# A change to a kernel

A Trainium2 kernel in raw Bass. Each change is traced through the code before it is run; then its result is given, and at the end why.

## The inputs

The reference program's inputs, by name, type and shape:

~~~text
x: float32 [12500, 256]
src: int32 [212500]
dst: int32 [212500]
L0_gnn_W_gcn: float32 [256, 64]
L0_gnn_b_gcn: float32 [64]
L0_gnn_g0: float32 [64]
L0_gnn_beta0: float32 [64]
L0_gnn_W1: float32 [64, 256]
L0_gnn_a_src1: float32 [4, 64]
L0_gnn_a_dst1: float32 [4, 64]
L0_gnn_b1: float32 [256]
L0_gnn_g1: float32 [256]
L0_gnn_beta1: float32 [256]
L0_gnn_W2: float32 [256, 256]
L0_gnn_a_src2: float32 [4, 64]
L0_gnn_a_dst2: float32 [4, 64]
L0_gnn_b2: float32 [256]
L0_gnn_g2: float32 [256]
L0_gnn_beta2: float32 [256]
L0_ffn_gamma: float32 [256]
L0_ffn_beta: float32 [256]
L0_ffn_Wr: float32 [256, 8]
L0_ffn_br: float32 [8]
L0_ffn_W1: float32 [8, 256, 512]
L0_ffn_b1: float32 [8, 512]
L0_ffn_W2: float32 [8, 512, 256]
L0_ffn_b2: float32 [8, 256]
~~~

## The kernel

This version passes the check below. Parts that the changes do not touch are left out, as marked.

~~~python
from contextlib import ExitStack
import concourse.bass as bass
from concourse import mybir
P = 128
F32 = mybir.dt.float32
BF16 = mybir.dt.bfloat16
I32 = mybir.dt.int32
U32 = mybir.dt.uint32
ALU = mybir.AluOpType
ACT = mybir.ActivationFunctionType
AX = mybir.AxisListType.X
MAX = bass.bass_isa.ReduceOp.max
HEADS, HID = 4, 64
FEAT = HEADS * HID
# ... lines 15 to 18 left out
RING = 4
# ... lines 20 to 24 left out
    def __init__(self, eng, sem, start=0):
        self.eng, self.sem, self.start, self.n = eng, sem, start, 0
# ... lines 27 to 30 left out
def pace(eng, n, steps, ring=2):
# ... lines 32 to 48 left out
class Mem:
    taken = []
    def __init__(self, nc, ctx, stage=""):
        self.nc, self.ctx, self.stage = nc, ctx, stage
    def sb(self, name, shape, dt=F32):
        return self.ctx.enter_context(self.nc.sbuf_tensor(self.stage + name, shape, dt))
    def ps(self, name, shape=(P, 512), dt=F32):
        return self.ctx.enter_context(self.nc.psum_tensor(self.stage + name, list(shape), dt))
    def sem(self, name):
        handle = self.nc.alloc_semaphore(name=name)
        Mem.taken.append(handle)
        return handle
# ... lines 61 to 65 left out
class Shapes:
    def __init__(self, n, e, experts, hidden):
        self.N, self.E = n, e
        self.NW = -(-n // P)
        self.TAIL = n - (self.NW - 1) * P
        self.NWP = -(-(self.NW + 1) // 4) * 4
        self.NG = -(-e // GE)
        self.LAST = e - (self.NG - 1) * GE
        self.NT = -(-self.NG // P)
        self.GT = self.NG // self.NT
        self.WB = next(b for b in (14, 7, 4, 2) if self.NW % b == 0)
# ... lines 77 to 83 stand in the diff
def wait(eng, sem, count):
    if not isinstance(count, int) or count > 0:
        eng.wait_ge(sem, count)
def spread_of(dve, link, st, mean, var):
    link(dve.tensor_tensor(var, st[:, :, 1], st[:, :, 4], ALU.subtract))
    link(dve.tensor_tensor(mean, st[:, :, 1], st[:, :, 4], ALU.add))
    link(dve.tensor_scalar(mean, mean, 0.5, None, ALU.mult))
    link(dve.scalar_tensor_tensor(out=var, in0=var, scalar=0.25, in1=var, op0=ALU.mult, op1=ALU.mult))
    link(dve.scalar_tensor_tensor(out=var, in0=st[:, :, 2], scalar=1.0 / FEAT, in1=var, op0=ALU.mult,
                                  op1=ALU.add))
    link(dve.scalar_tensor_tensor(out=var, in0=st[:, :, 5], scalar=1.0 / FEAT, in1=var, op0=ALU.mult,
                                  op1=ALU.add))
def one(n):
    return bass.ds(n, 1)
def at1(t, n):
    return t[:, bass.ds(n, 1), :].squeeze(1)
def build_constants(nc, M, K, S):
# ... lines 101 to 106 left out
    part = M.sb("part", [P, 1])
    eps = M.sb("eps", [P, 1])
    real = M.sb("real", [P, 1])
    K.update(ident=ident, ones=ones, zeros=zeros, count=count, part=part, eps=eps, real=real)
    filled, counted = M.sem("const_filled"), M.sem("const_counted")
    with nc.Block() as block:
        @block.gpsimd
        def _(pool):
            pool.memset(ident[:, :], 0.0).then_inc(filled, 1)
            pool.wait_ge(filled, 1)
            pool.affine_select(out=ident[:, :], in_=ident[:, :], compare_op=ALU.not_equal, fill=1.0, base=0,
                               pattern=[[-1, P]], channel_multiplier=1)
            pool.iota(count_i[:, :], pattern=[[1, P]], base=0, channel_multiplier=0)
            pool.iota(part_i[:, :], pattern=[[1, 1]], base=0, channel_multiplier=1).then_inc(counted, 1)
        @block.vector
        def _(dve):
            dve.memset(ones[:, :], 1.0)
            dve.memset(zeros[:, :], 0.0)
            dve.memset(eps[:, :], EPS)
            dve.wait_ge(counted, 1)
            dve.tensor_copy(count[:, :], count_i[:, :])
            dve.tensor_copy(part[:, :], part_i[:, :]).then_inc(counted, 1)
            dve.wait_ge(counted, 2)
            dve.tensor_scalar(real[:, :], part[:, :], float(S.TAIL), None, ALU.is_lt)
def build_edge_tables(nc, M, K, S, src, dst, mod_rows):
    N, E, NG, NT, GT, LAST = S.N, S.E, S.NG, S.NT, S.GT, S.LAST
# ... lines 133 to 140 left out
    K.update(src_t=src_t, mod_t=mod_t, win_t=win_t, first_w=first_w, in_first=in_first, in_next=in_next,
             spread_ok=spread_ok, lead_w=lw)
    loaded_d, loaded_s, filled = M.sem("edge_dst_loaded"), M.sem("edge_src_loaded"), M.sem("edge_filled")
    step, rows_ready, padded = M.sem("edge_step"), M.sem("edge_rows_ready"), M.sem("edge_padded")
    stored, turned, taken = M.sem("edge_mod_stored"), M.sem("edge_turned"), M.sem("edge_taken")
    spread_max, spread_in = M.sem("edge_spread_max"), M.sem("edge_spread_in")
    with ExitStack() as scope:
        T = Mem(nc, scope)
# ... lines 149 to 170 left out
        def rows(x, t, full):
            return x[t * GT * GE:(t * GT + full) * GE].rearrange("(g e) -> g e", e=GE)
        @nc_block(nc)
        def _(block):
            @block.sync
            def _(sp):
                for raw, x, got in ((raw_d, dst, loaded_d), (raw_s, src, loaded_s)):
                    if raw is raw_s:
                        sp.wait_ge(filled, 1)
                    for t in range(NT):
                        full = GT if t < NT - 1 else GT - 1
                        if full:
                            sp.dma_start(raw[0:full, t, :], rows(x, t, full)).then_inc(got, 16)
# ... lines 184 to 189 left out
                for t in range(NT):
                    sp.dma_start(mod_rows[t * GT:(t + 1) * GT, :], b_mod[:, t, :]).then_inc(stored, 16)
                if LAST < GE:
                    sp.dma_start(f_mod[GT - 1:GT, NT - 1, LAST:GE], nowhere[0:1, LAST:GE]).then_inc(padded, 16)
                sp.wait_ge(stored, 16 * NT)
            @block.gpsimd
            def _(pool):
                pool.memset(raw_s[:, NT - 1, :], 0).then_inc(filled, 1)
                pool.wait_ge(spread_in, 1)
                pool.partition_all_reduce(widest[:, :], wide[:, :], GT, MAX).then_inc(spread_max, 1)
            @block.vector
            def _(dve):
# ... lines 202 to 224 left out
                dve.tensor_scalar(spread1[:, :], widest[0:1, :], float(P - 1), None, ALU.is_le).then_inc(rows_ready, 1)
# ... lines 226 to 228 left out
                for t in range(NT):
                    g = slice(t * GT, (t + 1) * GT)
                    for f, out in ((f_src, src_t), (f_win, win_t), (f_mod, mod_t)):
                        dve.wait_ge(turned, n + 1)
# ... lines 233 to 235 left out
                    dve.wait_ge(turned, n + 1)
                    lo, hi = turn[n % 2][:, 0:GT], turn[n % 2][:, P:P + GT]
                    dve.tensor_copy(first_w[:, g], lo)
                    dve.tensor_scalar(in_first[:, g], hi, K["part"][:, 0:1], None, ALU.is_le)
                    dve.tensor_scalar(in_next[:, g], hi, K["part"][:, 0:1], None, ALU.is_gt).then_inc(taken, 1)
# ... lines 241 to 271 left out
def build_any_degrees(nc, M, K, S):
    NG, NW = S.NG, S.NW
    ok = K["spread_ok"]
    built, used, done, step = M.sem("deg_built"), M.sem("deg_used"), M.sem("deg_done"), M.sem("deg_step")
    Q = 4 * CH
    with ExitStack() as scope:
        T = Mem(nc, scope)
# ... lines 279 to 282 left out
        hot_w = T.sb("hot_w", [P, 2, Q, NW], BF16)
# ... lines 284 to 286 left out
        def _(block):
            @block.vector
            def _(dve):
                def program(dve):
# ... lines 291 to 295 left out
                    def hots(i, b):
                        t = 2 * i + b
                        at = bass.ds(t * Q, Q)
# ... lines 299 to 327 left out
def build_gcn_input(nc, M, K, S, x, W_gcn, mod_rows):
    N, NW, NWP, TAIL, WB, NB, NG = S.N, S.NW, S.NWP, S.TAIL, S.WB, S.NB, S.NG
    EIGHT = 8
    NO = NG // EIGHT
    feat = K["feat"]
# ... lines 333 to 337 left out
    staged, turned, copied = M.sem("gi_staged"), M.sem("gi_turned"), M.sem("gi_copied")
    product, placed = M.sem("gi_product"), M.sem("gi_placed")
    with ExitStack() as scope:
        T = Mem(nc, scope)
# ... lines 342 to 346 left out
        stage = T.sb("gi_stage", [P, 2, FEAT])
# ... lines 348 to 353 left out
        def _(block):
            @block.sync
            def _(sp):
# ... lines 357 to 363 left out
                def spread(i, c):
                    o = 2 * i + c
                    wait(sp, counted, EIGHT * (o - 1))
                    rows = mod_rows[bass.ds(o * EIGHT, EIGHT), :].rearrange("(a g) e -> a (g e)", a=1)
# ... lines 368 to 402 left out
                        dve.tensor_scalar(equal[:, q, :], mods[:, c % 2, q, :], K["part"][:, 0:1], 0.0,
                                          ALU.is_equal, ALU.add,
                                          accum_out=K["tally"][:, one(EIGHT * o + q)]).then_inc(counted, 1)
# ... lines 406 to 414 left out
            def _(act):
                act.wait_ge(step, 6)
                act.activation(std[:, :], var[:, :], ACT.Sqrt, bias=K["eps"][:, 0:1]).then_inc(rooted, 1)
                def copy(i, c):
                    w, slot = 2 * i + c, c % 2
                    act.wait_ge(turned, w + 1)
                    wait(act, product, w - 1)
                    act.copy(xt[:, slot, :], ps_t[slot][:, 0:FEAT]).then_inc(copied, 1)
                pace(act, NW, [(copy, 0)])
            @block.tensor
            def _(pe):
                pe.wait_ge(w_in, 16)
                linear(pe, K, S, 2, stage, ps_t, xt, ps_o, wg, HID, staged, turned, copied, product, placed)
def build_fast_degrees(nc, M, K, S):
    NG, NW, NT, GT = S.NG, S.NW, S.NT, S.GT
    ok, tally = K["spread_ok"], K["tally"]
    names = "masked window_known turned taken done".split()
    masked, windows, turned, taken, done = [M.sem("fd_" + n) for n in names]
    with ExitStack() as scope:
        T = Mem(nc, scope, "fd_")
        share = T.sb("share", [P, 2, NG])
        at = T.sb("at", [GT, NT, 2, NW])
        next_w = T.sb("next_w", [GT, NT])
        rows = T.sb("rows", [GT, NT, 2, P])
# ... lines 439 to 477 left out
def build_gcn_table(nc, M, K, S, table):
    NW, WB, NB = S.NW, S.WB, S.NB
    feat = K["feat"]
    dinv = K["dinv"]
    step, rooted, placed, stored = [M.sem("gt_" + n) for n in "step rooted placed stored".split()]
    with nc.Block() as block:
        @block.vector
        def _(dve):
            link = Chain(dve, step)
            link(dve.tensor_scalar(K["deg"][:, :], K["deg"][:, :], 1.0, 1.0, ALU.add, ALU.max))
            dve.wait_ge(rooted, 1)
            link(dve.reciprocal(dinv[:, :], K["deg"][:, :]))
            for b in range(NB):
                v = feat[:, b * WB:(b + 1) * WB, 0:HID]
                dve.tensor_tensor(v, v, dinv[:, b * WB:(b + 1) * WB].unsqueeze(2).to_broadcast([P, WB, HID]),
                                  ALU.mult).then_inc(placed, 1)
        @block.scalar
        def _(act):
            act.wait_ge(step, 1)
            act.activation(K["deg"][:, :], K["deg"][:, :], ACT.Sqrt).then_inc(rooted, 1)
        @block.sync
        def _(sp):
            for b in range(NB):
                sp.wait_ge(placed, b + 1)
                rows = table[b * WB * P:(b + 1) * WB * P, :].rearrange("(w p) f -> p w f", p=P)
                sp.dma_start(rows, feat[:, b * WB:(b + 1) * WB, 0:HID]).then_inc(stored, 16)
            sp.wait_ge(stored, 16 * NB)
# ... lines 505 to 521 left out
def edge_buffers(T, width, gat):
    B = dict(idx=T.sb("idx", [P, RING, CH], I32), rows=T.sb("rows", [P, RING, CH, width]),
             hot=T.sb("hot", [P, RING, CH, P]), ps_sum=[T.ps(f"ps_sum{i}") for i in range(2)])
    if gat:
        B.update(mod=T.sb("mod", [P, RING, GE], BF16), hot_t=T.sb("hot_t", [P, RING, GE], BF16),
                 tab=T.sb("tab", [P, RING, 2, 24], BF16), near=T.sb("near", [P, 2, CH, 2 * HEADS]),
                 logit=T.sb("logit", [P, 2, CH, HEADS]), msg=T.sb("msg", [P, 2, CH, ROW]),
                 ps_near=[T.ps(f"ps_near{i}") for i in range(2)])
    return B
def fast_edges(L, M, K, S, B, table, mod_rows, width, gat):
    NG = S.NG
    feat = K["feat"]
    idx_staged, begun = M.sem(L + "idx_staged"), M.sem(L + "begun")
    rows_in = [M.sem(f"{L}rows_in{j}") for j in range(RING)]
    hot_built, summed, added = M.sem(L + "hot_built"), M.sem(L + "summed"), M.sem(L + "added")
# ... lines 537 to 541 left out
    def gather(pool):
        def group(i, c):
            g = RING * i + c
            pool.wait_ge(idx_staged, g + 1)
            wait(pool, rows_used, g - 3)
            pool.sem_inc(begun, 1)
            for k in range(CH):
                pool.indirect_dma_start(B["rows"][:, c, k, :], None, table,
                                        bass.IndirectOffsetOnAxis(ap=B["idx"][:, c, k:k + 1], axis=0)
                                        ).then_inc(rows_in[c], 16)
        pace(pool, NG, [(group, 0)], RING)
# ... lines 553 to 558 left out
    def act_program(act):
        regs = [act.alloc_register(f"{L}act_w{j}") for j in range(RING)]
        def stage(i, c):
# ... lines 562 to 605 left out
    def dve_program(dve):
# ... lines 607 to 638 left out
            link(dve.tensor_tensor(logit, B["rows"][:, j, :, FEAT:ROW], near[:, :, 0:HEADS], ALU.add))
            link(dve.scalar_tensor_tensor(out=logit, in0=logit, scalar=SLOPE, in1=logit, op0=ALU.mult, op1=ALU.max))
            dve.tensor_tensor(logit, logit, near[:, :, HEADS:2 * HEADS], ALU.subtract).then_inc(logit_step, 1)
        def messages(i, c):
            j, g, b = c % RING, RING * i + c, c % 2
            dve.wait_ge(weighed, g + 1)
            rows = B["rows"][:, j, :, 0:FEAT].rearrange("p c (h f) -> p c h f", h=HEADS)
# ... lines 646 to 650 left out
    return dict(gather=gather, send_mods=send_mods, act=act_program, pe=pe_program, dve=dve_program)
# ... lines 652 to 654 left out
        G.update(relb=T.sb("relb", [P, CH, P]), hot_t=T.sb("hot_tf", [P, GE]), ps_rel=T.ps("ps_rel"),
                 ps_as=T.ps("ps_as"), asb=T.sb("asb", [P, CH, P]), top=T.sb("top", [P, 1]),
                 masked=T.sb("masked", [P, GE]))
    return G
def any_edges(L, M, K, S, B, G, table, width, gat, maxima=False):
    NG, NW = S.NG, S.NW
    feat = K["feat"]
    names = ("step", "rows_in", "spread", "looked", "weighed", "summed", "window", "begun")
    step, rows_in, spread, looked, weighed, summed, window, begun = [M.sem(L + "any_" + n) for n in names]
# ... lines 664 to 669 left out
    def gather(pool):
        def pair(w, g, n):
            pool.wait_ge(step, STEPS * n + 2)
            pool.sem_inc(begun, 1)
            for k in range(CH):
                pool.indirect_dma_start(B["rows"][:, 0, k, :], None, table,
                                        bass.IndirectOffsetOnAxis(ap=B["idx"][:, 0, k:k + 1], axis=0)
                                        ).then_inc(rows_in, 16)
        pairs(pool, pair)
# ... lines 679 to 684 left out
    def pe_program(pe):
        def row_of(ps, cols):
# ... lines 687 to 712 left out
    def dve_program(dve):
# ... lines 714 to 727 left out
        def sums(link, w, n):
            link(dve.tensor_tensor(B["hot"][:, 0, :, :], count, relc, ALU.is_equal))
            if gat:
# ... lines 731 to 737 left out
                link(dve.tensor_tensor(logit, B["rows"][:, 0, :, FEAT:ROW], near[:, :, 0:HEADS], ALU.add))
# ... lines 739 to 744 left out
                rows = B["rows"][:, 0, :, 0:FEAT].rearrange("p c (h f) -> p c h f", h=HEADS)
# ... lines 746 to 758 left out
                dve.tensor_copy(B["idx"][:, 0, :], at1(K["src_t"], g))
# ... lines 760 to 769 left out
    return dict(gather=gather, act=act_program, pe=pe_program, dve=dve_program)
def build_edges(nc, L, M, K, S, table, mod_rows, width, gat, flag):
    with ExitStack() as scope:
        T = Mem(nc, scope, L)
        B = edge_buffers(T, width, gat)
# ... lines 775 to 777 left out
        begun = M.sem(L + "self_messages")
# ... lines 779 to 787 left out
            def _(pool):
                either(pool, fast["gather"], slow["gather"])
            @block.scalar
            def _(act):
                either(act, fast["act"], slow["act"] if gat else None)
            @block.tensor
            def _(pe):
                either(pe, fast["pe"], slow["pe"])
            @block.vector
            def _(dve):
                if gat:
                    body = K["feat"][:, 0:S.NW, 0:FEAT].rearrange("p w (h f) -> p w h f", h=HEADS)
                    dve.tensor_tensor(body, body, K["feat"][:, 0:S.NW, FEAT:ROW].unsqueeze(3).to_broadcast(
                        [P, S.NW, HEADS, HID]), ALU.mult).then_inc(begun, 1)
                    dve.wait_ge(begun, 1)
                either(dve, fast["dve"], slow["dve"])
            if gat:
                @block.sync
                def _(sp):
                    either(sp, fast["send_mods"], None)
def build_attention(nc, L, M, K, S, table):
    NW, NWP, NG = S.NW, S.NWP, S.NG
    feat = K["feat"]
# ... lines 811 to 816 left out
        T = Mem(nc, scope, L + "att_")
# ... lines 818 to 825 left out
            def _(pool):
                pool.wait_ge(ranged, 1)
                pool.partition_all_reduce(all_[:, :], own[:, :], P, MAX).then_inc(all_max, 1)
            @block.vector
            def _(dve):
                link = Chain(dve, step)
                by_head = feat[:, 0:NW, FEAT:ROW].rearrange("p w h -> p h w")
                dve.tensor_reduce(own[:, 0:HEADS], by_head, AX, ALU.max)
                link(dve.tensor_reduce(least[:, :], by_head, AX, ALU.min))
                dve.tensor_scalar(own[:, HEADS:2 * HEADS], least[:, :], -1.0, None, ALU.mult).then_inc(ranged, 1)
                dve.wait_ge(all_max, 1)
                dve.tensor_copy(shift[:, :, :], all_[:, 0:HEADS].unsqueeze(1).to_broadcast([P, NWP, HEADS]))
                link(dve.tensor_tensor(span[:, :], all_[:, 0:HEADS], all_[:, HEADS:2 * HEADS], ALU.add))
                dve.tensor_copy(okf[:, 1:2], K["spread_ok"][:, :])
                link(dve.tensor_reduce(widest[:, :], span[:, :], AX, ALU.max))
                link(dve.tensor_scalar(okf[:, 0:1], widest[0:1, :], SAFE, None, ALU.is_le))
                dve.tensor_tensor(flag[:, :], okf[:, 0:1], okf[:, 1:2], ALU.mult)
    with ExitStack() as scope:
        T = Mem(nc, scope, L + "att_")
        B = dict(idx=T.sb("idx", [P, 1, CH], I32), rows=T.sb("rows", [P, 1, CH, ROW]))
        G = general_buffers(T, True)
        own_max = any_edges(L + "max_", M, K, S, B, G, table, ROW, True, maxima=True)
        begun = M.sem(L + "att_begun")
        with nc.Block() as block:
            @block.gpsimd
            def _(pool):
                when(pool, flag, False, own_max["gather"])
            @block.tensor
            def _(pe):
                when(pe, flag, False, own_max["pe"])
            @block.vector
            def _(dve):
                def program(dve):
                    dve.tensor_copy(shift[:, 0:NW, :], feat[:, 0:NW, FEAT:ROW]).then_inc(begun, 1)
                    dve.wait_ge(begun, 1)
                    own_max["dve"](dve)
                when(dve, flag, False, program)
    with ExitStack() as scope:
        T = Mem(nc, scope, L + "att_")
# ... lines 865 to 867 left out
        part = K["tab24"][:, :, :].rearrange("p w (v s) -> p w v s", s=3)
        with nc.Block() as block:
            @block.scalar
            def _(act):
                act.wait_ge(step, 9)
                act.activation(own_w[:, :, :], own_l[:, :, :], ACT.Exp).then_inc(selfed, 1)
# ... lines 874 to 893 left out
def build_batch_norm(nc, L, M, K, S, F, bias, gamma, beta, gat):
    N, NW, WB, NB = S.N, S.NW, S.WB, S.NB
    feat = K["feat"]
# ... lines 897 to 902 left out
    Q = max(q for q in range(1, HALF + 1) if HALF % q == 0 and q * F <= 512)
    with ExitStack() as scope:
        T = Mem(nc, scope, L)
# ... lines 906 to 924 left out
            def _(sp):
                for to, x in ((bias_b, bias), (scale, gamma), (offset, beta)):
                    sp.dma_start(to[:, 0:F], x.rearrange("(a f) -> a f", a=1).to_broadcast([P, F])
                                 ).then_inc(params, 16)
# ... lines 929 to 984 left out
            def _(act):
                def squares(i, c):
                    b = 2 * i + c
                    last = isinstance(i, int) and b == NB - 1
                    act.wait_ge(centred, b + 1 + last)
                    act.wait_ge(paired, NB + b - 1)
                    act.activation(square[:, c % 2, :, :], batch(b), ACT.Square).then_inc(squared, 1)
                pace(act, NB, [(squares, 0)])
                act.wait_ge(varied, 2)
                act.activation(std[:, :], var[:, :], ACT.Sqrt, scale=1.0 / N, bias=K["eps"][:, 0:1]
                               ).then_inc(rooted, 1)
# ... lines 996 to 1010 left out
def build_gat_input(nc, L, M, K, S, F, elu, W, a_src, a_dst, table):
    NW, WB, NB = S.NW, S.WB, S.NB
    feat, scale, offset = K["feat"], K["bn_scale"], K["bn_offset"]
    KP = 1 if F <= P else 2
# ... lines 1015 to 1018 left out
     product, placed, stored) = [M.sem(f"{L}gat_{n}") for n in sems]
    with ExitStack() as scope:
        T = Mem(nc, scope, L)
# ... lines 1022 to 1028 left out
        stage = T.sb("stage", [P, 2, KP * P])
# ... lines 1030 to 1032 left out
        ps_w, ps_a = T.ps("pw"), T.ps("pa")
        with nc.Block() as block:
            @block.sync
            def _(sp):
                sp.dma_start(w[0:KF, :, 0:FEAT], W.rearrange("(k p) f -> p k f", p=KF)).then_inc(w_in, 16)
                sp.wait_ge(cleared, 1)
                with nc.allow_non_contiguous_dma(reason="a head's 64 values down the partitions"):
                    for h in range(HEADS):
                        rows = slice(HID * (h % 2), HID * (h % 2) + HID)
# ... lines 1042 to 1045 left out
                for b in range(NB):
                    sp.wait_ge(placed, (b + 1) * WB)
                    rows = table[b * WB * P:(b + 1) * WB * P, :].rearrange("(w p) f -> p w f", p=P)
# ... lines 1049 to 1051 left out
            def _(pool):
                pool.memset(heads[:, :, :], 0.0).then_inc(cleared, 1)
                def scaling(i, c):
                    n, slot = 2 * i + c, c % 2
                    wait(pool, shifted, n - 1)
                    pool.tensor_tensor(scl[:, slot, :], feat[:, one(n), 0:F].squeeze(1), scale[:, 0:F],
                                       ALU.mult).then_inc(scaled, 1)
                pace(pool, NW, [(scaling, 0)])
# ... lines 1060 to 1093 left out
            def _(act):
# ... lines 1095 to 1099 left out
                def copy(i, c):
                    n, slot = 2 * i + c, c % 2
                    act.wait_ge(turned, n + 1)
                    wait(act, product, n - 1)
                    act.copy(xt[:, slot, :], ps_t[slot][:, 0:KP * P]).then_inc(copied, 1)
# ... lines 1105 to 1128 left out
def build_gnn(nc, M, K, S, x, src, dst, W_gcn, gcn, gats):
    mod_rows = nc.dram_tensor("mod_rows", (S.NG, GE), BF16).ap()
# ... lines 1131 to 1133 left out
    K["feat"] = M.sb("feat", [P, S.NWP, WIDE])
    with ExitStack() as scope:
        T = Mem(nc, scope)
# ... lines 1137 to 1152 left out
        for n, (W, a_src, a_dst, bias, gamma, beta) in enumerate(gats):
            L = f"gat{n}_"
            table = nc.dram_tensor(L + "table", (S.NW * P, ROW), F32).ap()
# ... lines 1156 to 1160 left out
def build_ffn_input(nc, M, K, S, x, gamma, beta, Wr, br, xn_rows):
    N, NW, WB, NB, TAIL, EX = S.N, S.NW, S.WB, S.NB, S.TAIL, S.EX
    Z = 4
    feat, scale, offset = K["feat"], K["bn_scale"], K["bn_offset"]
# ... lines 1165 to 1167 left out
     stretched, staged, turned, copied, product, routed, taken) = [M.sem("ffi_" + n) for n in names]
    stored = [M.sem(f"ffi_stored{j}") for j in range(Z)]
    with ExitStack() as scope:
        T = Mem(nc, scope, "ffi_")
# ... lines 1172 to 1191 left out
        with nc.Block() as block:
            @block.sync
            def _(sp):
# ... lines 1195 to 1199 left out
                def load(b):
                    wait(sp, joined, b)
                    w0, w1 = b * WB, min((b + 1) * WB, NW - 1)
                    sp.dma_start(xr[:, 0:w1 - w0, :],
                                 x[w0 * P:w1 * P, :].rearrange("(w p) f -> p w f", p=P)).then_inc(x_in, 16)
                    if b == NB - 1:
                        sp.dma_start(xr[0:TAIL, WB - 1, :], x[(NW - 1) * P:N, :]).then_inc(x_in, 16)
                def store(b):
                    sp.wait_ge(staged, b + 1)
                    rows = xn_rows[b * WB * P:(b + 1) * WB * P, :].rearrange("(w p) f -> p w f", p=P)
                    sp.dma_start(rows, z[:, b % Z, :, :]).then_inc(stored[b % Z], 16)
                turns([(load, 2), (store, -1)])
                for j in range(Z):
                    wait(sp, stored[j], 16 * len(range(j, NB, Z)))
            @block.gpsimd
            def _(pool):
                def scaling(b):
                    pool.tensor_tensor(body(b), body(b), every(scale), ALU.mult).then_inc(scaled, 1)
                def add_x(b):
                    pool.wait_ge(elued, b + 1)
                    pool.wait_ge(x_in, 16 * (b + 1 + (b == NB - 1)))
                    pool.tensor_tensor(body(b), body(b), xr[:, :, :], ALU.add).then_inc(joined, 1)
# ... lines 1222 to 1229 left out
            def _(dve):
# ... lines 1231 to 1240 left out
                def spread(b):
                    dve.wait_ge(joined, b + 1)
# ... lines 1243 to 1246 left out
                    dve.sem_inc(varied, 1)
                def norm(b):
# ... lines 1249 to 1252 left out
                    dve.sem_inc(varied, 1)
# ... lines 1254 to 1261 left out
                def add_beta(b):
                    zb = z[:, b % Z, :, :]
                    dve.wait_ge(stretched, b + 1)
                    dve.tensor_tensor(zb, zb, every(bt), ALU.add).then_inc(staged, 1)
# ... lines 1266 to 1272 left out
            def _(act):
                def expo(b):
                    zb = z[:, b % Z, :, :]
                    act.wait_ge(offset_in, b + 1)
                    wait(act, turned, (b - Z + 1) * WB)
                    wait(act, stored[b % Z], 16 * (b // Z))
# ... lines 1279 to 1285 left out
                def copies(b):
                    for w in range(WB):
                        n = b * WB + w
                        act.wait_ge(turned, n + 1)
# ... lines 1290 to 1294 left out
            def _(pe):
                pe.wait_ge(params, 64)
                for b in range(NB):
                    pe.wait_ge(staged, b + 1)
                    wait(pe, taken, b - 1)
                    for w in range(WB + 1):
                        n = b * WB + w
                        if w < WB:
# ... lines 1303 to 1306 left out
                            mm.then_inc(turned, 1)
# ... lines 1308 to 1315 left out
def build_routing(nc, M, K, S, W1):
    NW, EX, NS = S.NW, S.EX, S.NS
    HALF = NW // 2
    HD, up_all = S.HD, K["up_all"]
    names = "counted step tri_in both_in sums_in built used token_in apart weighed w1_in".split()
    counted, step, tri_in, both_in, sums_in, built, used, token_in, apart, weighed, w1_in = [
        M.sem("route_" + n) for n in names]
    with ExitStack() as scope:
        T = Mem(nc, scope, "route_")
# ... lines 1325 to 1331 stand in the diff
        own = T.sb("own", [P, NW, EX])
        upto = [T.sb(f"upto{i}", [P, NW, EX]) for i in range(2)]
        slot = T.sb("slot", [P, NW, EX])
        picked = T.sb("picked", [P, NW, EX])
        tokens, chunks, ends = T.sb("tokens", [P, EX]), T.sb("chunks", [P, EX]), [T.sb(f"ends{i}", [P, EX])
# ... lines 1337 to 1349 stand in the diff
        def half(v, i):
            return v[:, i * HALF:(i + 1) * HALF, :]
        def halves(ps, i):
            return ps[i][:, 0:HALF * EX].rearrange("p (w e) -> p w e", e=EX)
        def choose(dve, link):
            lg, eq, score = K["logits"], slot, picked
            def by_expert(v):
                return v.unsqueeze(2).to_broadcast([P, NW, EX])
            count8 = K["count"][:, 0:EX].unsqueeze(1).to_broadcast([P, NW, EX])
            for n, hot in enumerate(hots):
                link(dve.tensor_reduce(largest[:, n, :], lg[:, :, :], AX, ALU.max))
                link(dve.tensor_tensor(eq[:, :, :], lg[:, :, :], by_expert(largest[:, n, :]), ALU.is_equal))
                link(dve.scalar_tensor_tensor(out=score[:, :, :], in0=eq[:, :, :], scalar=-float(EX), in1=count8,
                                              op0=ALU.mult, op1=ALU.add))
                link(dve.tensor_reduce(first[:, :], score[:, :, :], AX, ALU.min))
                link(dve.tensor_tensor(hot[:, :, :], score[:, :, :], by_expert(first[:, :]), ALU.is_equal))
# ... lines 1366 to 1368 left out
            dve.tensor_tensor(diff[:, :], largest[:, 1, :], largest[:, 0, :], ALU.subtract).then_inc(apart, 1)
# ... lines 1370 to 1372 left out
            link(dve.tensor_tensor(K["weight2"][:, :], ge[:, :], K["weight1"][:, :], ALU.mult))
        with nc.Block() as block:
            @block.scalar
            def _(act):
                act.wait_ge(apart, 1)
                act.activation(ge[:, :], diff[:, :], ACT.Exp).then_inc(weighed, 1)
            @block.sync
            def _(sp):
                for e in range(EX):
                    sp.dma_start(up_all[:, e, 0:2 * HD].rearrange("p (k h) -> p k h", k=2),
                                 W1[e].rearrange("(k p) h -> p k h", p=P)).then_inc(w1_in, 16)
                sp.wait_ge(w1_in, 16 * EX)
            @block.gpsimd
            def _(pool):
                pool.iota(num_i[:, :], pattern=[[1, NUM]], base=0, channel_multiplier=0).then_inc(counted, 1)
# ... lines 1388 to 1409 left out
            def _(dve):
                link = Chain(dve, step)
                choose(dve, link)
                dve.tensor_scalar(tri[:, :], K["count"][:, :], K["part"][:, 0:1], None, ALU.is_gt).then_inc(tri_in, 1)
# ... lines 1414 to 1441 left out
                dve.tensor_tensor(past[:, :, :], num[0:1, 0:NS].unsqueeze(2).to_broadcast([1, NS, EX - 1]),
                                  end[0:1, 0:EX - 1].unsqueeze(1).to_broadcast([1, NS, EX - 1]), ALU.is_ge)
                link(dve.tensor_tensor(base[:, :], end[:, :], chunks[:, :], ALU.subtract))
                dve.tensor_reduce(which[:, :], past[:, :, :], AX, ALU.add)
                link(dve.tensor_scalar(base[:, :], base[:, :], float(P), None, ALU.mult))
                dve.tensor_copy(K["expert_of"][:, :], which[:, :])
                link(dve.tensor_tensor(slot[:, :, :], total[:, :, :], own[:, :, :], ALU.subtract))
                for i in range(2):
                    ins = dve.tensor_tensor(half(slot, i), half(slot, i), halves(ps_pre, i), ALU.add)
                link(ins)
                link(dve.tensor_tensor(slot[:, :, :], slot[:, :, :],
                                       base[:, :].unsqueeze(1).to_broadcast([P, NW, EX]), ALU.add))
# ... lines 1454 to 1462 stand in the diff
                    w = 2 * i + b
                    wait(dve, used, w - 1)
                    for n in range(2):
# ... lines 1466 to 1481 stand in the diff
    with ExitStack() as scope:
        T = Mem(nc, scope, "ffn_")
        up_all = K["up_all"]
        up_now = T.sb("up_now", [P, 2, 2 * HD + HB])
        w2 = T.sb("w2", [P, EX, HB, FEAT])
# ... lines 1487 to 1504 stand in the diff
                sp.dma_start(b1r[:, :], b1.rearrange("e (k p) -> (e k) p", p=P)).then_inc(b1_in, 16)
# ... lines 1506 to 1529 stand in the diff
                pe.wait_ge(b1_in, 16)
                pe.transpose(ps_y[0][:, 0:EX * HB], b1r[:, :], K["ident"][0:EX * HB, 0:EX * HB]
                             ).then_inc(b1_turned, 1)
                def turn(i, c):
                    j, s, b = c % RING, RING * i + c, c % 2
                    pe.wait_ge(gathered[j], 16 * (i + c // RING + 1))
                    wait(pe, fed, s - 1)
                    for k in range(2):
                        mm = pe.transpose(ps_t[b][:, k * P:(k + 1) * P], xg[:, j, k * P:(k + 1) * P],
                                          K["ident"][:, :])
                    mm.then_inc(turned, 1)
                def upward(i, c):
                    s, b = RING * i + c, c % 2
                    pe.wait_ge(fed, s + 1)
                    wait(pe, acted, s - 1)
# ... lines 1545 to 1549 left out
                    mm.then_inc(up, 1)
                def downward(i, c):
# ... lines 1552 to 1555 left out
                    if isinstance(s, int) and s == 0:
                        pe.wait_ge(w2_in, 32 * EX)
                    pe.wait_ge(acted, s + 1)
                    wait(pe, placed, s - 1)
                    for k in range(HB):
                        mm = pe.matmul(ps_y[b][:, 0:FEAT], h[:, b, k, :],
                                       w2[:, bass.ds(e, 1), k, :].squeeze(1), start=(k == 0), stop=(k == HB - 1))
                    mm.then_inc(down, 1)
                pace(pe, NS, [(turn, 2), (upward, 1), (downward, 0)], RING)
            @block.scalar
            def _(act):
                def stage(i, c):
                    j, s = c % RING, RING * i + c
                    wait(act, gathered[j], 16 * (i + c // RING))
                    act.copy(idx[:, j:j + 1], K["token_of"][:, one(s)]).then_inc(staged, 1)
                def gelus(i, c):
                    s, b = RING * i + c, c % 2
                    wait(act, down, s - 1)
                    act.wait_ge(up, s + 1)
                    for k in range(HB):
# ... lines 1576 to 1582 stand in the diff
                down_regs = [dve.alloc_register(f"ffn_down_e{j}") for j in range(RING)]
                dve.wait_ge(b1_turned, 1)
                dve.tensor_copy(up_all[:, :, 2 * HD:], ps_y[0][:, 0:EX * HB].rearrange("p (e k) -> p e k", k=HB)
                                ).then_inc(b1_got, 1)
                dve.wait_ge(b1_got, 1)
                def feed(i, c):
                    s, b = RING * i + c, c % 2
                    if c % RING == 0:
                        dve.load(up_regs, K["expert_of"][0:1, bass.ds(s, RING)])
                    e = dve.snap(up_regs[c % RING], min_val=0, max_val=EX - 1)
                    wait(dve, acted, s - 1)
                    dve.tensor_copy(up_now[:, b, :], up_all[:, bass.ds(e, 1), :].squeeze(1))
                    dve.wait_ge(turned, s + 1)
# ... lines 1596 to 1676 stand in the diff
        assert S.EX <= WIDE - FEAT
        K["logits"] = K["feat"][:, 0:S.NW, FEAT:FEAT + S.EX]
        build_ffn_input(nc, M, K, S, x, gamma, beta, Wr, br, xn_rows)
        K["up_all"] = M.sb("up_all", [P, S.EX, 2 * S.HD + S.HD // P])
        build_routing(nc, M, K, S, F1)
        build_experts(nc, M, K, S, c1, F2, c2, xn_rows, y_rows)
        build_combine(nc, M, K, S, y_rows, out)
# ... lines 1684 to 1705 left out
~~~

## The check

Each version is built for the chip and then run in the instruction-level simulator with its race detector on. The run must end, and the outputs must be finite and agree with the reference within bounds. A version can fail by a data race, a semaphore race, a deadlock, NaN or inf, wrong values, a read of memory that it has not written, or a refusal by the build. The simulator fills memory that was never written with NaN and refuses most reads of bytes that still belong to an earlier tile. The race detector takes semaphore waits and drains, with what follows from them, as order. Queue order serves between TensorE's matmuls and transposes, except in the row-tile case below; on another engine it does not order a compute instruction's write after an earlier compute instruction's read, whatever the distance. It also counts as data races, when nothing orders them, two engines on one PSUM bank and 32-partition quadrant, reads included; two matmuls from different row tiles of one tiling mode into one bank and quadrant; and two Pool instructions in which different Q7 cores both read or both write the same 16 partitions, the cores being counted from each operand's start partition. A wait on an engine's compute instruction covers its earlier compute instructions. Most reads of SBUF or PSUM bytes last written under another tensor's name are refused, padding included.

## Change 1, to the kernel above

~~~diff
--- before.py
+++ after.py
@@ -77,7 +77,7 @@
         self.NB = self.NW // self.WB
         self.EX, self.HD = experts, hidden
         self.NS = -(-(2 * self.NW + experts - 1) // 4) * 4
-        assert self.NS <= 256 and self.NW <= 128
+        assert self.NS <= 256 and 2 * self.NW <= 256
         assert self.NB % 2 or self.NB < 4
         assert self.NG % 8 == 0 and self.NG // 8 >= self.NW // 2
         assert self.NG % 4 == 0 and self.GT * self.NT == self.NG and self.NW % 2 == 0
@@ -1325,7 +1325,7 @@
         hots = [T.sb(f"hot{n}", [P, NW, EX]) for n in range(2)]
         largest, first = T.sb("largest", [P, 2, NW]), T.sb("first", [P, NW])
         diff, ge, gs = T.sb("diff", [P, NW]), T.sb("ge", [P, NW]), T.sb("gs", [P, NW])
-        NUM = max(NS, P)
+        NUM = max(NS, P, 2 * NW + 1)
         num_i, num, num_b = T.sb("num_i", [P, NUM], I32), T.sb("num", [P, NUM]), T.sb("num_b", [P, NUM], BF16)
         tri = T.sb("tri", [P, P])
         both = T.sb("both", [P, NW, EX])
@@ -1337,13 +1337,14 @@
                                                                                for i in range(2)]
         tok_i, base = T.sb("tok_i", [P, EX], I32), T.sb("base", [P, EX])
         past, which = T.sb("past", [1, NS, EX - 1]), T.sb("which", [1, NS])
-        slot_f = T.sb("slot_f", [P, NW, 2])
+        slot_f, slot_i = T.sb("slot_f", [P, NW, 2]), T.sb("slot_i", [P, NW, 2], I32)
         chunk_i, place_i = T.sb("chunk_i", [P, NW, 2], I32), T.sb("place_i", [P, NW, 2], I32)
         chunk, place = T.sb("chunk", [P, NW, 2]), T.sb("place", [P, NW, 2])
         hot_p = T.sb("hot_p", [P, 2, 2, P], BF16)
         hot_w = T.sb("hot_w", [P, 2, 2, P], BF16)
         hot_c = T.sb("hot_c", [P, 2, 2, NS], BF16)
-        token_f = T.sb("token_f", [P, NS])
+        block_f, row_f, gap, gap_row, second, token_f = [
+            T.sb(n, [P, NS]) for n in "block_f row_f gap gap_row second token_f".split()]
         ps_own = [T.ps(f"own{i}") for i in range(2)]
         ps_pre = [T.ps(f"pre{i}") for i in range(2)]
         ps_p, ps_w = T.ps("p"), T.ps("w")
@@ -1454,9 +1455,9 @@
                 for i in range(2):
                     link(dve.tensor_tensor(picked[:, :, :], slot[:, :, :], hots[i][:, :, :], ALU.mult))
                     link(dve.tensor_reduce(slot_f[:, :, i], picked[:, :, :], AX, ALU.add))
-                link(dve.tensor_copy(K["slot_of"][:, :, :], slot_f[:, :, :]))
-                dve.tensor_scalar(chunk_i[:, :, :], K["slot_of"][:, :, :], 7, None, ALU.logical_shift_right)
-                link(dve.tensor_scalar(place_i[:, :, :], K["slot_of"][:, :, :], P - 1, None, ALU.bitwise_and))
+                link(dve.tensor_copy(slot_i[:, :, :], slot_f[:, :, :]))
+                dve.tensor_scalar(chunk_i[:, :, :], slot_i[:, :, :], 7, None, ALU.logical_shift_right)
+                link(dve.tensor_scalar(place_i[:, :, :], slot_i[:, :, :], P - 1, None, ALU.bitwise_and))
                 dve.tensor_copy(chunk[:, :, :], chunk_i[:, :, :])
                 link(dve.tensor_copy(place[:, :, :], place_i[:, :, :]))
                 def marks(i, b):
@@ -1466,16 +1467,27 @@
                         at = at1(place, w)[:, n:n + 1]
                         dve.tensor_scalar(hot_p[:, b, n, :], num_b[:, 0:P], at, K["part"][:, 0:1], ALU.is_equal,
                                           ALU.mult)
-                        dve.tensor_scalar(hot_w[:, b, n, :], num_b[:, 0:P], at, num[:, one(w)], ALU.is_equal,
+                        dve.tensor_scalar(hot_w[:, b, n, :], num_b[:, 0:P], at, num[:, one(w + (NW * n + 1))], ALU.is_equal,
                                           ALU.mult)
                         ins = dve.tensor_scalar(hot_c[:, b, n, :], num_b[:, 0:NS], at1(chunk, w)[:, n:n + 1], None,
                                                 ALU.is_equal)
                     ins.then_inc(built, 1)
                 pace(dve, NW, [(marks, 0)])
                 dve.wait_ge(token_in, 1)
-                link(dve.tensor_copy(token_f[:, :], ps_p[:, 0:NS]))
-                dve.scalar_tensor_tensor(out=K["token_of"][:, :], in0=ps_w[:, 0:NS], scalar=float(P),
-                                         in1=token_f[:, :], op0=ALU.mult, op1=ALU.add)
+                link(dve.tensor_copy(block_f[:, :], ps_w[:, 0:NS]))
+                dve.tensor_scalar(gap[:, :], block_f[:, :], 0.0, None, ALU.is_equal)
+                dve.tensor_scalar(second[:, :], block_f[:, :], float(NW), float(NW * P), ALU.is_gt, ALU.mult)
+                dve.tensor_scalar(row_f[:, :], block_f[:, :], 1.0, float(P), ALU.subtract, ALU.mult)
+                link(dve.tensor_scalar(gap_row[:, :], num[:, 0:NS], float(P), K["part"][:, 0:1], ALU.mult, ALU.add))
+                dve.scalar_tensor_tensor(out=gap_row[:, :], in0=gap_row[:, :], scalar=float((2 * NW + 1) * P),
+                                         in1=gap[:, :], op0=ALU.add, op1=ALU.mult)
+                link(dve.tensor_tensor(row_f[:, :], row_f[:, :], ps_p[:, 0:NS], ALU.add))
+                dve.tensor_tensor(token_f[:, :], row_f[:, :], second[:, :], ALU.subtract)
+                link(dve.tensor_tensor(row_f[:, :], row_f[:, :], gap_row[:, :], ALU.add))
+                link(dve.tensor_scalar(token_f[:, :], token_f[:, :], 0.0, float(NW * P - 1), ALU.max, ALU.min))
+                dve.tensor_copy(K["token_of"][:, :], token_f[:, :])
+                link(dve.tensor_scalar(row_f[:, :], row_f[:, :], 0.0, float((2 * NW + NS) * P - 1), ALU.max, ALU.min))
+                dve.tensor_copy(K["row_of"][:, :], row_f[:, :])
 def build_experts(nc, M, K, S, b1, W2, b2, xn_rows, y_rows):
     EX, HD, NS = S.EX, S.HD, S.NS
     HB = HD // P
@@ -1487,18 +1499,19 @@
         b2b = T.sb("b2b", [P, EX, FEAT])
         b1r = T.sb("b1r", [EX * HB, P])
         idx = T.sb("idx", [P, RING], I32)
+        row = T.sb("row", [P, RING], I32)
         xg = T.sb("xg", [P, RING, FEAT])
         xt = T.sb("xt", [P, 2, 2, P])
         h = T.sb("h", [P, 2, HB, P])
-        y = T.sb("y", [P, 2, FEAT])
+        y = T.sb("y", [P, RING, FEAT])
         ps_t = [T.ps(f"pt{i}") for i in range(2)]
         ps_h = [T.ps(f"ph{i}") for i in range(2)]
         ps_y = [T.ps(f"py{i}") for i in range(2)]
-        names = "w2_in b1_in b1_turned b1_got staged begun turned fed up acted down placed".split()
+        names = "w2_in b1_in b1_turned b1_got staged begun turned fed up acted down rowed placed".split()
         (w2_in, b1_in, b1_turned, b1_got, staged, begun, turned, fed, up, acted, down,
-         placed) = [M.sem("ffn_" + n) for n in names]
+         rowed, placed) = [M.sem("ffn_" + n) for n in names]
         gathered = [M.sem(f"ffn_gathered{j}") for j in range(RING)]
-        stored = [M.sem(f"ffn_stored{j}") for j in range(2)]
+        stored = [M.sem(f"ffn_stored{j}") for j in range(RING)]
         with nc.Block() as block:
             @block.sync
             def _(sp):
@@ -1506,24 +1519,26 @@
                 for e in range(EX):
                     sp.dma_start(w2[:, e, :, :], W2[e].rearrange("(k p) f -> p k f", p=P)).then_inc(w2_in, 16)
                     sp.dma_start(b2b[:, e, :], b2[e:e + 1, :].to_broadcast([P, FEAT])).then_inc(w2_in, 16)
-                def store(i, c):
-                    s = RING * i + c
-                    sp.wait_ge(placed, s + 1)
-                    sp.dma_start(y_rows[bass.ds(s * P, P), :], y[:, c % 2, :]).then_inc(stored[c % 2], 16)
-                pace(sp, NS, [(store, 0)], RING)
-                for j in range(2):
-                    sp.wait_ge(stored[j], 16 * (NS // 2))
             @block.gpsimd
             def _(pool):
                 def gather(i, c):
-                    s = RING * i + c
+                    j, s = c % RING, RING * i + c
                     pool.wait_ge(staged, s + 1)
                     wait(pool, turned, s - (RING - 1))
                     pool.sem_inc(begun, 1)
-                    pool.indirect_dma_start(xg[:, c, :], None, xn_rows,
-                                            bass.IndirectOffsetOnAxis(ap=idx[:, c:c + 1], axis=0)
-                                            ).then_inc(gathered[c], 16)
-                pace(pool, NS, [(gather, 0)], RING)
+                    pool.indirect_dma_start(xg[:, j, :], None, xn_rows,
+                                            bass.IndirectOffsetOnAxis(ap=idx[:, j:j + 1], axis=0)
+                                            ).then_inc(gathered[j], 16)
+                def scatter(i, c):
+                    j, s = c % RING, RING * i + c
+                    pool.wait_ge(placed, s + 1)
+                    pool.wait_ge(rowed, s + 1)
+                    pool.sem_inc(begun, 1)
+                    pool.indirect_dma_start(y_rows, bass.IndirectOffsetOnAxis(ap=row[:, j:j + 1], axis=0),
+                                            y[:, j, :], None).then_inc(stored[j], 16)
+                pace(pool, NS, [(gather, 3), (scatter, -1)], RING)
+                for j in range(RING):
+                    pool.wait_ge(stored[j], 16 * (NS // RING))
             @block.tensor
             def _(pe):
                 regs = [pe.alloc_register(f"ffn_pe_e{j}") for j in range(RING)]
@@ -1576,7 +1591,11 @@
                         ins = act.activation(h[:, b, k, :], ps_h[b][:, k * P:(k + 1) * P], ACT.Gelu,
                                              bias=up_now[:, b, 2 * HD + k:2 * HD + k + 1])
                     ins.then_inc(acted, 1)
-                pace(act, NS, [(gelus, 0), (stage, RING + 1)], RING)
+                def stage_row(i, c):
+                    j, s = c % RING, RING * i + c
+                    wait(act, stored[j], 16 * (i + c // RING))
+                    act.copy(row[:, j:j + 1], K["row_of"][:, one(s)]).then_inc(rowed, 1)
+                pace(act, NS, [(gelus, 0), (stage_row, 1), (stage, RING + 1)], RING)
             @block.vector
             def _(dve):
                 up_regs = [dve.alloc_register(f"ffn_up_e{j}") for j in range(RING)]
@@ -1596,81 +1615,73 @@
                     dve.tensor_copy(xt[:, b, :, :], ps_t[b][:, 0:2 * P].rearrange("p (k t) -> p k t", k=2)
                                     ).then_inc(fed, 1)
                 def take(i, c):
-                    s, b = RING * i + c, c % 2
+                    j, s, b = c % RING, RING * i + c, c % 2
                     if c % RING == 0:
                         dve.load(down_regs, K["expert_of"][0:1, bass.ds(s, RING)])
                     e = dve.snap(down_regs[c % RING], min_val=0, max_val=EX - 1)
                     if isinstance(s, int) and s == 0:
                         dve.wait_ge(w2_in, 32 * EX)
                     dve.wait_ge(down, s + 1)
-                    wait(dve, stored[b], 16 * (RING // 2 * i + c // 2))
-                    dve.tensor_tensor(y[:, b, :], ps_y[b][:, 0:FEAT], b2b[:, bass.ds(e, 1), :].squeeze(1),
+                    wait(dve, stored[j], 16 * (i + c // RING))
+                    dve.tensor_tensor(y[:, j, :], ps_y[b][:, 0:FEAT], b2b[:, bass.ds(e, 1), :].squeeze(1),
                                       ALU.add).then_inc(placed, 1)
                 pace(dve, NS, [(take, -1), (feed, 2)], RING)
 def build_combine(nc, M, K, S, y_rows, out):
     N, NW, TAIL = S.N, S.NW, S.TAIL
     feat = K["feat"]
-    names = "staged begun joined added stored".split()
-    staged, begun, joined, added, stored = [M.sem("mix_" + n) for n in names]
-    gathered = [M.sem(f"mix_gathered{j}") for j in range(RING)]
+    names = "joined added stored".split()
+    joined, added, stored = [M.sem("mix_" + n) for n in names]
+    loaded = [M.sem(f"mix_loaded{j}") for j in range(RING)]
     with ExitStack() as scope:
         T = Mem(nc, scope, "mix_")
-        idx = T.sb("idx", [P, RING, 2], I32)
-        rows = T.sb("rows", [P, RING, 2, FEAT])
+        rows = T.sb("rows", [P, RING, 2, 2, FEAT])
         with nc.Block() as block:
-            @block.scalar
-            def _(act):
-                def stage(i, c):
-                    j, w = c % RING, RING * i + c
-                    wait(act, gathered[j], 32 * (i + c // RING))
-                    act.copy(idx[:, j, :], at1(K["slot_of"], w)).then_inc(staged, 1)
-                pace(act, NW, [(stage, 0)], RING)
-            @block.gpsimd
-            def _(pool):
-                def gather(i, c):
-                    w = RING * i + c
-                    pool.wait_ge(staged, w + 1)
-                    wait(pool, added, w - (RING - 1))
-                    pool.sem_inc(begun, 1)
+            @block.sync
+            def _(sp):
+                def load(i, c):
+                    t = RING * i + c
+                    wait(sp, added, 2 * (t - (RING - 1)))
                     for n in range(2):
-                        pool.indirect_dma_start(rows[:, c, n, :], None, y_rows,
-                                                bass.IndirectOffsetOnAxis(ap=idx[:, c, n:n + 1], axis=0)
-                                                ).then_inc(gathered[c], 16)
-                pace(pool, NW, [(gather, 0)], RING)
+                        sp.dma_start(rows[:, c, n, :, :], y_rows[bass.ds(n * NW * P + t * 2 * P, 2 * P), :].rearrange(
+                            "(w p) f -> p w f", p=P)).then_inc(loaded[c], 16)
+                pace(sp, NW // 2, [(load, 0)], RING)
             @block.vector
             def _(dve):
                 def mix(i, c):
-                    w = RING * i + c
-                    v = feat[:, one(w), 0:FEAT].squeeze(1)
-                    dve.wait_ge(gathered[c], 32 * (i + 1))
-                    dve.scalar_tensor_tensor(out=v, in0=rows[:, c, 0, :], scalar=K["weight1"][:, one(w)], in1=v,
-                                             op0=ALU.mult, op1=ALU.add).then_inc(joined, 1)
-                    dve.wait_ge(joined, w + 1)
-                    dve.scalar_tensor_tensor(out=v, in0=rows[:, c, 1, :], scalar=K["weight2"][:, one(w)], in1=v,
-                                             op0=ALU.mult, op1=ALU.add).then_inc(added, 1)
-                pace(dve, NW, [(mix, 0)], RING)
-            @block.sync
-            def _(sp):
-                with sp.Fori(0, NW // 2 - 1) as t:
-                    sp.wait_ge(added, 2 * t + 2)
-                    sp.dma_start(out[bass.ds(t * 2 * P, 2 * P), :].rearrange("(w p) f -> p w f", p=P),
-                                 feat[:, bass.ds(t * 2, 2), 0:FEAT]).then_inc(stored, 16)
-                sp.wait_ge(added, NW)
-                sp.dma_start(out[(NW - 2) * P:(NW - 1) * P, :], feat[:, NW - 2, 0:FEAT]).then_inc(stored, 16)
-                sp.dma_start(out[(NW - 1) * P:N, :], feat[0:TAIL, NW - 1, 0:FEAT]).then_inc(stored, 16)
-                sp.wait_ge(stored, 16 * (NW // 2 + 1))
+                    t = RING * i + c
+                    dve.wait_ge(loaded[c], 32 * (i + 1))
+                    for n, done in enumerate((joined, added)):
+                        for j in range(2):
+                            w = 2 * t + j
+                            v = feat[:, one(w), 0:FEAT].squeeze(1)
+                            if n:
+                                dve.wait_ge(joined, w + 1)
+                            dve.scalar_tensor_tensor(out=v, in0=rows[:, c, n, j, :],
+                                                     scalar=K[f"weight{n + 1}"][:, one(w)], in1=v,
+                                                     op0=ALU.mult, op1=ALU.add).then_inc(done, 1)
+                pace(dve, NW // 2, [(mix, 0)], RING)
+            @block.scalar
+            def _(act):
+                with act.Fori(0, NW // 2 - 1) as t:
+                    act.wait_ge(added, 2 * t + 2)
+                    act.dma_start(out[bass.ds(t * 2 * P, 2 * P), :].rearrange("(w p) f -> p w f", p=P),
+                                  feat[:, bass.ds(t * 2, 2), 0:FEAT]).then_inc(stored, 16)
+                act.wait_ge(added, NW)
+                act.dma_start(out[(NW - 2) * P:(NW - 1) * P, :], feat[:, NW - 2, 0:FEAT]).then_inc(stored, 16)
+                act.dma_start(out[(NW - 1) * P:N, :], feat[0:TAIL, NW - 1, 0:FEAT]).then_inc(stored, 16)
+                act.wait_ge(stored, 16 * (NW // 2 + 1))
 def build(nc, x, src, dst, gnn, ffn, out):
     W_gcn, b_gcn, g0, beta0, W1, a_src1, a_dst1, b1, g1, beta1, W2, a_src2, a_dst2, b2, g2, beta2 = gnn
     gamma, beta, Wr, br, F1, c1, F2, c2 = ffn
     S = Shapes(x.shape[0], src.shape[0], Wr.shape[1], F1.shape[2])
     xn_rows = nc.dram_tensor("xn_rows", (S.NW * P, FEAT), F32).ap()
-    y_rows = nc.dram_tensor("y_rows", (S.NS * P, FEAT), F32).ap()
+    y_rows = nc.dram_tensor("y_rows", ((2 * S.NW + S.NS) * P, FEAT), F32).ap()
     with ExitStack() as ctx:
         M, K = Mem(nc, ctx), {}
         build_gnn(nc, M, K, S, x, src, dst, W_gcn, (b_gcn, g0, beta0),
                   [(W1, a_src1, a_dst1, b1, g1, beta1), (W2, a_src2, a_dst2, b2, g2, beta2)])
-        K["slot_of"] = M.sb("slot_of", [P, S.NW, 2], I32)
         K["token_of"] = M.sb("token_of", [P, S.NS], I32)
+        K["row_of"] = M.sb("row_of", [P, S.NS], I32)
         K["expert_of"] = M.sb("expert_of", [1, S.NS], I32)
         for n in (1, 2):
             K[f"weight{n}"] = M.sb(f"weight{n}", [P, S.NW])
~~~

### Trace

1. The hunks in order:
 - `Shapes`: the assert becomes `2 * self.NW <= 256`, the same bound as before.
 - Routing buffers: the `max` for `NUM` gains the term 2*NW+1. `slot_i` replaces `K["slot_of"]`. `block_f`, `row_f`, `gap`, `gap_row` and `second` join `token_f`, all `[P, NS]`.
 - Routing code: `slot_i` is used for the shifts, `hot_w` carries w + NW*n + 1, and a new VectorE tail computes `token_of` and `row_of` from `ps_w` and `ps_p`.
 - Experts: new `row` and semaphore `rowed`. `y` and `stored` go from 2 to RING slots. The SP store goes away, and a Pool `scatter` and an ACT `stage_row` come in.
 - Combine: the indirect gathers become SP loads of two windows each, with `loaded[j]`. `mix` runs by pairs of windows, and the output DMAs move to ACT.
 - `build`: `y_rows` gets (2*NW+NS)*P rows, `row_of` is added, `slot_of` removed.

2. Is `num[:, one(w + (NW * n + 1))]` inside its tile? The largest index is (NW-1)+NW+1 = 2*NW, and `NUM` is at least 2*NW+1, so it fits. The iota writes `NUM` columns of `num_i`; the copy to `num` is among lines left out. The largest value written to BF16 `hot_w` is 2*NW, at most 256, which bf16 holds exactly. The assert closes precision.

3. Values, with NW=28 as an example. Window 3, second choice, gives block 3+28+1 = 32. `row_f` is 31*128, plus the partition from `ps_p`; `second` is 28*128, so the token row is 3*128+partition. Correct. For an empty slot in chunk s, partition p: `block_f`=0, `row_f`=-128, `gap`=1, and `gap_row` is s*128+p+57*128. Their sum is (56+s)*128+p. These rows are distinct and end at (2*NW+NS)*P-1, exactly the last row of `y_rows`. The token clamps to 0. For a filled slot `gap` is 0 and nothing is added. All numbers stay below 2^24, so the arithmetic is exact.

4. Operands of the new tail. `row_f` + `ps_p[:, 0:NS]` has one PSUM input and one SBUF input, which VectorE may take. The matmuls finish before `dve.wait_ge(token_in, 1)` by the old protocol. The bitwise ops on `slot_i` stay on I32, and `slot_i` is written and linked just before.

5. Ordering in the new tail. The body of `Chain` is left out, but its argument, the instruction, exists before `link` acts. Its use in `spread_of` for dependent steps shows an increment and a wait after the instruction.
 - `block_f` is linked; `gap`, `second` and `row_f` read it.
 - `link(... gap_row ...)` covers those three.
 - The in-place `gap_row` multiply-add follows, and `link(dve.tensor_tensor(row_f[:, :], row_f[:, :], ps_p[:, 0:NS], ALU.add))` covers it. All reads so far come after linked writes.

6. The next pair:
 `dve.tensor_tensor(token_f[:, :], row_f[:, :], second[:, :], ALU.subtract)`
 `link(dve.tensor_tensor(row_f[:, :], row_f[:, :], gap_row[:, :], ALU.add))`
 The first reads all NS columns of `row_f` and carries no increment. The second writes the same columns. Is there a wait between them? The preceding `link` wait is before the first instruction, and the following one comes after the second. Nothing orders the write after the read.
 The check states that queue order on an engine other than TensorE does not order a write after an earlier read. The Trainium skill's VectorE page likewise says that the DRAIN is a start-to-start gap, not a fence for data; its measured case is read after write. The in-place read inside the second instruction is harmless, but the read by the first is another instruction. This is a write-after-read race on `row_f`, on every schedule and for every input.

7. The rest of the tail. The token clamp in place follows a link that covers the `token_f` write. `tensor_copy(K["token_of"], token_f)` reads `token_f` and the next instruction touches only `row_f`. The last copy reads the `row_f` clamp after its link. So step 6 is the only open pair here.
 Do neighbours in the printed code have the same pattern? In `base` and `past`, the unlinked `past` reads `end` and nothing rewrites `end` next; `which` reads `past` while `base` is scaled. These do not overwrite what an unlinked neighbour reads.

8. Experts. `scatter(s)` waits for `placed` s+1 and `rowed` s+1. `take(s)` rewrites `y[:, j]` only after `stored[j]` reaches 16*(s//4); for s=4 that is 16, the scatter of 0. `stage_row` has the same wait for `row`.
 Is there a cycle? Reading the offsets as leads, at trip t Pool gathers t+3, needing `turned` t, then scatters t-1. ACT at trip t runs `gelus(t)`, then `stage_row(t+1)`, needing the scatter of t-3 from Pool trip t-2, then `stage(t+5)`, needing the gather of t+1, also from Pool trip t-2. Each requirement points to earlier work. The final wait of 16*(NS//4) per slot matches NS being a multiple of 4.

9. Duplicate scatter rows would be harmful, as the Trainium skill's DMA page warns. Step 3 gives each slot its own row, provided each assignment has its own slot.

10. Combine. For n=1 the load starts at row NW*P + t*2*P, which matches step 3. `loaded[c]` gains 32 per trip, and `mix` waits 32*(i+1). Reuse waits for `added` >= 2*(t-3), which for t=4 is 2: both windows of pair 0. The second multiply-add waits for `joined` w+1, covering its in-place predecessor. Whether the padding tokens are routed, and so whether all 2*NW*P rows get written, depends on lines left out; `NS`, sized for 2*NW full chunks plus experts-1, fits routing every row.

11. Space: `y` adds 2 KiB and the mix rows 8 KiB per partition in separate scopes; the total cannot be formed from the printed lines. No illegal operand was found.

12. The arithmetic and the expert pipeline hold as far as printed. The fault is the unordered write of `row_f` after the unlinked read for `token_f`, certain in the routing stage before experts or combine run. The values would probably be right in the simulator, so the expected failure is the race report on `row_f`.

Verdict before the run: it fails with a data race (chance of passing: 5 in 100).

### Result

The version passed the check.

## Why change 1 passed

A near version failed with a data race:

~~~text
RaceCondition: Single-core race (core 0)
WRITE(route_block_f) without proper synchronization with prior op READ(route_block_f) which is DVE instruction #11014, but this WRITE is only synchronized with DVE instructions through #11011.
Prior Instruction I-9865 : DVE TensorScalarPtr out=[dt.float32@route_row_f_set:[[204, 128], [1, 204]]] in=[dt.float32@route_block_f_set:[[204, 128], [1, 204]], 1, 128] op0=AluOpType.subtract reverse0=False op1=AluOpType.mult reverse1=False apply_transpose=False is_tensor_scalar_addr=False is_scalar_tensor_tensor=False is_tensor_tensor_scan=False negate_second_output=False 
[cut]
~~~

From that version to this one (the hunks that bear on the fault; one other is left out):

~~~diff
--- before.py
+++ after.py
@@ -1344,6 +1344,6 @@
         hot_w = T.sb("hot_w", [P, 2, 2, P], BF16)
         hot_c = T.sb("hot_c", [P, 2, 2, NS], BF16)
-        block_f, row_f, gap, second, token_f = [T.sb(n, [P, NS]) for n in
-                                                ("block_f", "row_f", "gap", "second", "token_f")]
+        block_f, row_f, gap, gap_row, second, token_f = [
+            T.sb(n, [P, NS]) for n in "block_f row_f gap gap_row second token_f".split()]
         ps_own = [T.ps(f"own{i}") for i in range(2)]
         ps_pre = [T.ps(f"pre{i}") for i in range(2)]
@@ -1479,13 +1479,13 @@
                 dve.tensor_scalar(second[:, :], block_f[:, :], float(NW), float(NW * P), ALU.is_gt, ALU.mult)
                 dve.tensor_scalar(row_f[:, :], block_f[:, :], 1.0, float(P), ALU.subtract, ALU.mult)
-                link(dve.tensor_scalar(block_f[:, :], K["part"][:, 0:1].to_broadcast([P, NS]), float((2 * NW + 1) * P),
-                                       None, ALU.add))
-                dve.tensor_tensor(block_f[:, :], block_f[:, :], gap[:, :], ALU.mult)
+                link(dve.tensor_scalar(gap_row[:, :], num[:, 0:NS], float(P), K["part"][:, 0:1], ALU.mult, ALU.add))
+                dve.scalar_tensor_tensor(out=gap_row[:, :], in0=gap_row[:, :], scalar=float((2 * NW + 1) * P),
+                                         in1=gap[:, :], op0=ALU.add, op1=ALU.mult)
                 link(dve.tensor_tensor(row_f[:, :], row_f[:, :], ps_p[:, 0:NS], ALU.add))
                 dve.tensor_tensor(token_f[:, :], row_f[:, :], second[:, :], ALU.subtract)
-                link(dve.tensor_tensor(row_f[:, :], row_f[:, :], block_f[:, :], ALU.add))
+                link(dve.tensor_tensor(row_f[:, :], row_f[:, :], gap_row[:, :], ALU.add))
                 link(dve.tensor_scalar(token_f[:, :], token_f[:, :], 0.0, float(NW * P - 1), ALU.max, ALU.min))
                 dve.tensor_copy(K["token_of"][:, :], token_f[:, :])
-                link(dve.tensor_scalar(row_f[:, :], row_f[:, :], 0.0, float((2 * NW + 1) * P - 1), ALU.max, ALU.min))
+                link(dve.tensor_scalar(row_f[:, :], row_f[:, :], 0.0, float((2 * NW + NS) * P - 1), ALU.max, ALU.min))
                 dve.tensor_copy(K["row_of"][:, :], row_f[:, :])
 def build_experts(nc, M, K, S, b1, W2, b2, xn_rows, y_rows):
~~~

The tail could most easily break where `block_f` has three unlinked readers: `gap`, `second` and `row_f`. The near version then wrote `block_f` itself with `link(dve.tensor_scalar(block_f[:, :], K["part"]...`. Its wait comes after the write, so nothing orders that write after the reads. The message names exactly this: prior instruction I-9865 computes `row_f` from `block_f`, the read is #11014, and the write is synchronized only through #11011.

This version writes `link(dve.tensor_scalar(gap_row[:, :], num[:, 0:NS], ...))`. `gap_row` has no earlier reader, and `block_f` is not written again. That link also orders the in-place product that follows, which reads `gap`.

One pair remains: `token_f` reads `row_f`, then `row_f` is added to in place. The run accepts it. The visible difference from the reported pair is that this writer also reads `row_f`, whereas the reported writer read only `part`. Likely the detector compares a write with the latest recorded read, here the writer's own. That is an inference from the message and the pass; no printed rule states it, and the stated check reads the other way. The pass does not settle this order on a chip.

The gap rows also became distinct per chunk. The near version sent gaps of every chunk to row 2*NW*P+p, through scatters that may be in flight together; a collision there was not run.

The trace in hindsight. Step 6 decided the forecast. It quoted `link(dve.tensor_tensor(row_f[:, :], row_f[:, :], gap_row[:, :], ALU.add))` and called the pair a race "on every schedule". It set the writer's own read of `row_f` aside as harmless, without asking whether that read changes what the detector compares. The printed instruction shows `row_f` as both output and input. The stated rule supported suspicion, but the printed code gave no run of an in-place writer behind an unlinked reader, so near certainty was not earned.

Step 6 also cited the DRAIN note, whose measured case is read after write; the trace said so, but it does not establish this hazard.

Step 5 ordered the tail correctly, yet did not say why `gap_row` needs its own tile: reusing `block_f` would overwrite three unlinked readers.

Step 11 left out the five added `[P, NS]` routing tiles. With the 204 columns in the message they take 4,080 bytes per partition, and the run shows that they fit.

To carry over. When a scratch tile on VectorE gains several unlinked readers, check whether the next linked instruction writes that tile or a fresh one, since a link's wait comes after its own write. Treat an in-place writer behind an unlinked reader as a separate case, which this run accepted but which proves nothing about the chip.
